# A change to a kernel

A Trainium2 kernel in raw Bass. Each change is traced through the code before it is run; then its result is given, and at the end why.

## The inputs

From the reference program:

~~~python
kernel_name = 'mk_prb_d1_jaxref_r8_335738'
_drawn_inputs = setup_inputs
def setup_inputs(seed: int=0):
    np.random.seed(seed)
    _w = jnp.asarray
    def _L0_attn_setup():
        import jax, jax.numpy as jnp
        import numpy as np
        B, T = (4, 256)
        D_MODEL = 128
        N_HEADS = 8
        HEAD_DIM = 32
        KV_LRANK = 64
        def _orthogonalize_per_head(w):
            chunks = w.reshape(N_HEADS, HEAD_DIM, D_MODEL)
            def ns(m):
                A = m @ m.T
                Bm = 1.5 * jnp.eye(HEAD_DIM, dtype=m.dtype) - 0.5 * A
                return Bm @ m
            return jax.vmap(ns)(chunks).reshape(w.shape)
        key = jax.random.key(seed)
        ks = jax.random.split(key, 6)
        def lin(k, out_dim, in_dim):
            bound = 1.0 / np.sqrt(in_dim)
            return jax.random.uniform(k, (out_dim, in_dim), jnp.float32, -bound, bound)
        Wq = _orthogonalize_per_head(lin(ks[0], N_HEADS * HEAD_DIM, D_MODEL))
        return {'x': jax.random.normal(ks[1], (B, T, D_MODEL), jnp.float32), 'Wq': Wq, 'Wkv_down': lin(ks[2], KV_LRANK, D_MODEL), 'Wk_up': lin(ks[3], N_HEADS * HEAD_DIM, KV_LRANK), 'Wv_up': lin(ks[4], N_HEADS * HEAD_DIM, KV_LRANK), 'Wo': lin(ks[5], D_MODEL, N_HEADS * HEAD_DIM)}
    _L0_attn_in = _L0_attn_setup()
    def _L0_ffn_setup():
        import jax, jax.numpy as jnp
        import numpy as np
        B, T, D, F, E = (4, 256, 128, 512, 8)
        key = jax.random.key(seed)
        k = jax.random.split(key, 7)
        x = jax.random.normal(k[0], (B, T, D), dtype=jnp.float32)
        wr = jax.random.normal(k[1], (D,), dtype=jnp.float32)
        br = jnp.zeros((), dtype=jnp.float32)
        W1 = jax.random.normal(k[2], (E, D, F), dtype=jnp.float32) * 0.02
        b1 = jnp.zeros((E, F), dtype=jnp.float32)
        W2 = jax.random.normal(k[3], (E, F, D), dtype=jnp.float32) * 0.02
        b2 = jnp.zeros((E, D), dtype=jnp.float32)
        return {'x': x, 'wr': wr, 'br': br, 'W1': W1, 'b1': b1, 'W2': W2, 'b2': b2}
    _L0_ffn_in = _L0_ffn_setup()
    _d = {'L0_attn_x': _L0_attn_in['x'], 'L0_attn_Wq': _L0_attn_in['Wq'], 'L0_attn_Wkv_down': _L0_attn_in['Wkv_down'], 'L0_attn_Wk_up': _L0_attn_in['Wk_up'], 'L0_attn_Wv_up': _L0_attn_in['Wv_up'], 'L0_attn_Wo': _L0_attn_in['Wo'], 'L0_ffn_wr': _L0_ffn_in['wr'], 'L0_ffn_br': _L0_ffn_in['br'], 'L0_ffn_W1': _L0_ffn_in['W1'], 'L0_ffn_b1': _L0_ffn_in['b1'], 'L0_ffn_W2': _L0_ffn_in['W2'], 'L0_ffn_b2': _L0_ffn_in['b2']}
    _x0 = _d['L0_attn_x']
    _d['L0_attn_x'] = jax.random.normal(jax.random.fold_in(jax.random.key(seed), 1), (32, 256, 128), dtype=_x0.dtype)
    del _x0
    return _d
def setup_inputs(seed=0):
    import zlib
    import numpy as np
    out = dict(_drawn_inputs(seed))
    spreads = {'L0_ffn_b1': (0.0, 0.8), 'L0_ffn_b2': (0.0, 0.8)}
    factors = {'L0_attn_Wq': 7.008,
     'L0_attn_Wkv_down': 4.32,
     'L0_attn_Wk_up': 6.992,
     'L0_attn_Wv_up': 4.04,
     'L0_attn_Wo': 4.083,
     'L0_ffn_wr': 6.754,
     'L0_ffn_W1': 8.0,
     'L0_ffn_W2': 8.0}
    for name, (base, spread) in spreads.items():
        noise = np.random.default_rng([zlib.crc32(name.encode()), seed]).standard_normal(out[name].shape)
        drawn = base * np.exp(spread * noise) if base else spread * noise
        out[name] = jnp.asarray(drawn.astype(out[name].dtype))
    for name, factor in factors.items():
        out[name] = (out[name] * factor).astype(out[name].dtype)
    return out
~~~

## The kernel

This version passes the check below. Parts that the changes do not touch are left out, as marked.

~~~python
from contextlib import ExitStack
import concourse.bass as bass
from concourse import mybir
P = 128
F32 = mybir.dt.float32
F16 = mybir.dt.float16
I32 = mybir.dt.int32
ALU = mybir.AluOpType
ACT = mybir.ActivationFunctionType
AX = mybir.AxisListType
WS = 16.0
EPS = 1e-5
def attention_moe_block(nc, x, wqT, wkvd, wkupT, wvupT, woT, wr, br, W1, b1T, W2, b2, out):
    B, T, D = x.shape
    HD = 32
    NH = wqT.shape[1] // HD
    R = wkvd.shape[0]
    E, _, F = W1.shape
    NTOK = B * T
    NC = NTOK // P
    SB = 4 * P
    NSB = NTOK // SB
    HG = 4
    NG = NH // HG
    NU = NSB * NG
# ... lines 26 to 36 stand in the diff
    SCALE = float(HD) ** -0.5
    assert T == 2 * P and D == P and SB == 2 * T and FC * P == F and R == 64
# ... lines 39 to 45 stand in the diff
        def sb(name, shape, dt):
            return ctx.enter_context(nc.sbuf_tensor(name, shape, dt))
        def sem(name):
            return ctx.enter_context(nc.semaphore(name))
# ... lines 50 to 59 left out
        vt = sb("vt", [P, 2, 4, NH * HD], F32)
# ... lines 61 to 73 left out
        sel = sb("sel", [P, E, P], F16)
        b1c = sb("b1c", [P, E * FC], F32)
        route = sb("route", [P, 184], F32)
# ... lines 77 to 89 stand in the diff
        wr_f, br_f = prob_f[:, 2176:2177], prob_f[:, 2304:2305]
        wr_i, wr_c, wr_d = prob_f[:, 2180:2181].bitcast(I32), prob_f[:, 2181:2182], prob_f[:, 2182:2183]
        b2_f = prob_f[:, 2432:2432 + D]
        stats = padd_f[:, 0:NC * 6].rearrange("p (c s) -> p c s", s=6)
        lnb = padd_f[:, 384:384 + NC * 6].rearrange("p (s c) -> p s c", c=NC)
        ones16 = padd_f[0:16, 768:768 + SB // 2].bitcast(F16)
# ... lines 96 to 106 stand in the diff
        n_e, nt_e, off_e, iota_e = (route[:, 96 + 8 * i:104 + 8 * i] for i in range(4))
        nt_i = route[:, 128:136].bitcast(I32)
# ... lines 109 to 114 stand in the diff
        h32 = xTl[:, 0:2048].bitcast(F32).rearrange("p (a n) -> p a n", a=2)
# ... lines 116 to 126 left out
        bank = [psum[:, i, :] for i in range(8)]
        sp_small = sem("sp_small")
# ... lines 129 to 143 stand in the diff
        pe_fold = sem("pe_fold")
        dve_ws = sem("dve_ws")
        dve_stat = sem("dve_stat")
        dve_stat2 = sem("dve_stat2")
        dve_var = sem("dve_var")
        dve_ln = sem("dve_ln")
# ... lines 150 to 157 left out
        pe_key = sem("pe_key")
        dve_rank = sem("dve_rank")
        dve_rt = sem("dve_rt")
# ... lines 161 to 166 left out
        dve_ql = sem("dve_ql")
        dve_kl = sem("dve_kl")
        act_v = sem("act_v")
# ... lines 170 to 186 left out
        pool_scat = [sem(f"pool_scat{i}") for i in range(2)]
# ... lines 188 to 193 left out
        dve_fTl = sem("dve_fTl")
        pe_h = sem("pe_h")
        act_h32 = sem("act_h32")
# ... lines 197 to 199 left out
        dve_y = sem("dve_y")
# ... lines 201 to 216 left out
        def _(sp):
# ... lines 218 to 230 left out
                sp.dma_start(dst, src).then_inc(sp_small, 16)
# ... lines 232 to 241 stand in the diff
                    sp.wait_ge(dve_lw, e - EARLY - 1)
                sp.dma_start(lraw[i][:, 0:F], W1[e]).then_inc(sp_lw[i], 16)
                sp.dma_start(lraw[i][:, F:2 * F].rearrange("p (c d) -> p c d", c=FC),
                             W2[e].rearrange("(c p) d -> p c d", p=P)).then_inc(sp_lw[i], 16)
            def store_late(e):
                i = e % 2
                sp.wait_ge(dve_lw, e - EARLY + 1)
# ... lines 249 to 260 stand in the diff
            def load_stack(v, k):
                def part(row, side, src):
# ... lines 263 to 278 left out
            def load_w2(e):
                g = 4 + e // 2
                sp.wait_ge(pool_scat[g % 2], 128 * (g // 2 + 1))
                if e >= EARLY:
# ... lines 283 to 298 stand in the diff
                    load_w2(first + 1)
# ... lines 300 to 324 left out
            def load_group(g):
                sp.dma_start(xs[:, 4 * (g % 2):4 * (g % 2) + 4, :],
# ... lines 327 to 333 stand in the diff
                if t >= NB:
                    sp.wait_ge(act_h32, t - NB + 1)
                sp.dma_start(w1_f[:, t % NB, :], wsplit[bass.ds(e, 1), :, 0:W1E // 2].squeeze(0)).then_inc(sp_w1[t % NB], 16)
            def first_weights():
# ... lines 338 to 344 stand in the diff
                sp.wait_ge(pe_fT, NB - 3)
                load_group(2)
# ... lines 347 to 353 stand in the diff
                        sp.wait_ge(pe_fT, t - 2)
                        load_group((t + 2) // 4)
# ... lines 356 to 383 stand in the diff
                body(it, 0, False, False)
# ... lines 385 to 396 left out
        def _(pool):
            c = [0]
            def step(ins):
                c[0] += 1
                ins.then_inc(pool_const, 1)
                pool.wait_ge(pool_const, c[0])
# ... lines 403 to 410 left out
            step(nc.gpsimd.affine_select(out=earlier, in_=earlier, compare_op=ALU.is_gt, fill=-1.0,
                                         base=0, pattern=[[1, P]], channel_multiplier=-1))
            step(nc.gpsimd.iota(iota_ei, pattern=[[1, E]], base=0, channel_multiplier=0))
# ... lines 414 to 430 stand in the diff
                step(nc.gpsimd.tensor_copy(wr_c, wr_i))
# ... lines 432 to 436 left out
            norm(0)
# ... lines 438 to 459 stand in the diff
                    pool.wait_ge(pool_scat[g % 2], 128 * (g // 2))
                nc.gpsimd.indirect_dma_start(
                    out=xsort, out_offset=bass.IndirectOffsetOnAxis(ap=pos[:, j:j + 1], axis=0),
                    in_=xn_all[:, j, :], in_offset=None).then_inc(pool_scat[g % 2], 16)
            def gather(s, i):
# ... lines 465 to 467 left out
                nc.gpsimd.indirect_dma_start(
                    out=yg[:, s % 2, i, :], out_offset=None, in_=ysort,
                    in_offset=bass.IndirectOffsetOnAxis(ap=pos[:, j:j + 1], axis=0)
                ).then_inc(pool_g[s % 2], 16)
# ... lines 472 to 478 stand in the diff
                        pool.wait_ge(sp_st[par], 16 * NT // 8)
                done = 0
                for n in range(8):
                    bb, h = n // 4, n % 4
                    if u < NU - 2 and n in (1, 3, 5, 6)[:3 + u // (NU // 2)]:
                        pool.wait_ge(act_exp, 8 * u + n + 1)
                        if h == 1 and u > 0:
                            pool.wait_ge(pe_pv, 2 * (u - 1) + bb + 1)
# ... lines 487 to 492 stand in the diff
                        if j < NC:
# ... lines 494 to 497 left out
        def _(act):
            n = [0]
            def cast(dst, src, scale):
                n[0] += 1
                nc.scalar.activation(dst, src, ACT.Copy, scale=scale).then_inc(act_cast, 1)
            def norm(s):
                for ch in (4 * s, 4 * s + 1):
                    ins = nc.scalar.activation(xn_all[:, ch, :], acc[:, ch, :], ACT.Identity,
                                               scale=lnb[:, 3, ch:ch + 1], bias=lnb[:, 4, ch:ch + 1])
                ins.then_inc(act_xn, 1)
            def evac(s):
# ... lines 509 to 520 stand in the diff
                    j = (k + 2) % 4
                    act.wait_ge(sp_stk[j], (v - 2 - j) * 24 + 96)
                nc.scalar.activation(split[:, k % 2, 1, :], bank[b], ACT.Copy,
                                     scale=1.0 / WS).then_inc(act_qh, 1)
            def k_high(v, k, b=7):
# ... lines 526 to 529 left out
                nc.scalar.activation(split[:, k % 2, 2, :], bank[b], ACT.Copy,
# ... lines 531 to 537 stand in the diff
                if not isinstance(v, int) or v >= 4:
                    act.wait_ge(pe_pv, v * 2 - 4 - 2 * (k % 2))
                nc.scalar.activation(vt[:, (k // 2) % 2, 2 * (k % 2):2 * (k % 2) + 2, :].rearrange("p a c -> p (a c)"),
                                     bank[6], ACT.Copy, scale=1.0 / WS).then_inc(act_v, 1)
# ... lines 542 to 557 left out
            def max_T(w, b=4):
# ... lines 559 to 561 left out
                nc.scalar.activation(mT[0:16, :], bank[b][:, 0:64].bitcast(F16)[0:16, :],
                                     ACT.Copy).then_inc(act_mT, 1)
            def late_weights(e):
# ... lines 565 to 578 stand in the diff
                    if qk:
# ... lines 580 to 589 left out
# ... lines 590 to 597 stand in the diff
# ... lines 598 to 610 left out
            act.wait_ge(dve_ln, 1)
            norm(0)
            norm(1)
            norm(2)
# ... lines 615 to 624 stand in the diff
                    cast(b1c[:], b1c[:], WS)
                    cast(b2s[0:E, :], b2_f[0:E, :], WS)
                    cast(b2s[32:32 + E, :], b2_f[32:32 + E, :], WS)
# ... lines 628 to 633 stand in the diff
                    root(2)
# ... lines 635 to 637 left out
                if s == 5:
# ... lines 639 to 660 stand in the diff
                body(it, False, False)
# ... lines 662 to 665 left out
# ... lines 666 to 671 stand in the diff
            V.memset(b2s[:], 0.0).then_inc(dve_set, 1)
            c = [0]
            def step(ins):
                c[0] += 1
                ins.then_inc(dve_keys, 1)
                dve.wait_ge(dve_keys, c[0])
            def statistics(s):
                if s < 4:
                    dve.wait_ge(sp_x0[s], 16)
                else:
                    dve.wait_ge(sp_x[s // 4], 16)
                for ch in range(4 * s, 4 * s + 4):
                    V.bn_stats(stats[:, ch:ch + 1, :], acc[:, ch:ch + 1, :]).then_inc(dve_stat, 1)
            def variance(q):
# ... lines 686 to 695 left out
                V.scalar_tensor_tensor(lnb[:, 1, ch], lnb[:, 2, ch], 1.0 / D, lnb[:, 1, ch],
                                       ALU.mult, ALU.add).then_inc(dve_var, 1)
            def scale_bias(q):
# ... lines 699 to 705 stand in the diff
            def low_T(s):
                dve.wait_ge(act_xTh, s + 1)
                cols = slice(s * SB, (s + 1) * SB)
                V.tensor_tensor(xTl[:, cols], bank[2 + s % 3], xTh[:, cols], ALU.subtract).then_inc(dve_xTl, 1)
# ... lines 710 to 720 left out
            def weight_lows():
                dve.wait_ge(act_cast, 4)
                low(wq_s[:, 1, :], wq_f, wq_s[:, 0, :], WS)
                low(b2s[32:32 + E, :], b2_f[32:32 + E, :], b2s[32:32 + E, :], WS)
# ... lines 725 to 746 stand in the diff
                    V.tensor_tensor_scan(cum.rearrange("p e c -> p (e c)"), place,
                                         bank[5], 0.0, ALU.mult, ALU.add).then_inc(dve_rank, 1)
# ... lines 749 to 760 left out
                if part == 4:
# ... lines 762 to 767 stand in the diff
                if part == 6:
# ... lines 769 to 772 left out
            def tile_experts(part):
                if part == 0:
                    dve.wait_ge(pe_v, 6)
                    step(V.tensor_tensor(cmp, ct_e.unsqueeze(1).broadcast_to([P, 88, E]),
                                         iota_t.unsqueeze(2).broadcast_to([P, 88, E]), ALU.is_le))
                else:
                    step(V.reduce_sum(tsum, cmp, AX.X))
                    step(V.tensor_scalar(tsum, tsum, float(E - 1), None, ALU.min))
                    V.tensor_copy(texp[:], tsum).then_inc(dve_rt, 1)
            def row_max(w, n, k):
                dve.wait_ge(pe_s, 8 * w + n + 1)
                bb, h = n // 4, n % 4
                col = 4 * h + 2 * bb
                if n == 0 and (not isinstance(w, int) or w >= 2):
                    dve.wait_ge(pe_mT, w - 1)
                V.tensor_reduce(negm[:, k % 2, col:col + 2], bank[n % 2].rearrange("p (a c) -> p a c", a=2),
                                AX.X, ALU.max, negate=True).then_inc(dve_max, 1)
# ... lines 790 to 826 left out
            def late_low(e):
                i = e % 2
                dve.wait_ge(act_lw, e - EARLY + 1)
                V.scalar_tensor_tensor(lblk[i][:, :, 1, :], lraw[i].rearrange("p (b n) -> p b n", b=8), WS,
                                       lblk[i][:, :, 0, :], ALU.mult, ALU.subtract).then_inc(dve_lw, 1)
            def body(it, half, first, last):
                for k in range(UPI):
                    u = unit_of(it, k)
                    f = first and k == 0
# ... lines 836 to 857 stand in the diff
# ... lines 858 to 886 left out
            def y_out(t):
                dve.wait_ge(pe_y, t + 1)
                if t % 4 == 0 and t >= 8:
                    dve.wait_ge(sp_st[t // 4 % 2], t // 8 * 16)
                V.reduce_sum(ys[:, t % 8, :], bank[2 + t % 2][:, 0:2 * D].rearrange("p (a d) -> p d a", a=2), AX.X
                             ).then_inc(dve_y, 1)
# ... lines 893 to 903 left out
# ... lines 904 to 917 stand in the diff
                    scale_bias(2)
                    statistics(12)
                if s == 4:
                    k_low(1, 1)
                    q_low(1, 1)
                    statistics(13)
# ... lines 924 to 938 stand in the diff
                body(it, 0, False, False)
            key_add(NU // 2 - 1, 7, 2)
            for t in range(2):
# ... lines 942 to 957 stand in the diff
# ... lines 958 to 965 left out
        def _(pe):
# ... lines 967 to 972 left out
            def proj_q(v, sbv, k, b=6):
                cols, toks = slice(k % 2 * P, (k % 2 + 1) * P), bass.ds(sbv * SB, SB)
                split_mm(bank[b], wq_s[:, 0, cols], wq_s[:, 1, cols], xTh[:, toks], xTl[:, toks]
                         ).then_inc(pe_q, 1)
            def proj_k(v, sbv, k, b=7):
                cols, toks = slice(k % 2 * P, (k % 2 + 1) * P), bass.ds(sbv * SB, SB)
                split_mm(bank[b], wk_s[:, 0, cols], wk_s[:, 1, cols], xTh[:, toks], xTl[:, toks]
                         ).then_inc(pe_k, 1)
# ... lines 981 to 1078 left out
            def body(it, half, first, last):
                for k in range(UPI):
                    u = unit_of(it, k)
                    f = first and k == 0
                    qk = not (last and k >= 1)
                    nxt = not (last and k == 3)
# ... lines 1085 to 1102 stand in the diff
                            mm(bank[5], earlier, oh.rearrange("p e c -> p (e c)"), start=True, stop=True).then_inc(pe_rank, 1)
                        if n == 2 and half == 0 and first and k == 1:
                            pe.wait_ge(dve_rank, 2)
# ... lines 1106 to 1112 stand in the diff
                                pe.wait_ge(dve_acc, it * 2 + k // 2 - 1)
# ... lines 1114 to 1160 left out
            for s in range(3, NSB):
                token_T(s)
                if s == 3:
                    pe.wait_ge(dve_ws, 4)
# ... lines 1165 to 1171 stand in the diff
                    pe.wait_ge(dve_ql, 1)
# ... lines 1173 to 1181 left out
                if s == 14:
                    pe.wait_ge(dve_kl, 3)
                    transpose_max(0, 0, 7)
# ... lines 1185 to 1199 stand in the diff
            pe.wait_ge(dve_rt, 3)
            pe.wait_ge(dve_max, 8 * (NU // 2 - 1) + LEAD + 8)
            tok_T(0)
            tok_T(1)
            values(NU - 1, 3, 1, NU // 2)
# ... lines 1205 to 1223 stand in the diff
            body(NIT - 1, 1, False, True)
# ... lines 1225 to 1261 left out
~~~

## The check

Each version is built for the chip and then run in the instruction-level simulator with its race detector on. The run must end, and the outputs must be finite and agree with the reference within bounds. A version can fail by a data race, a semaphore race, a deadlock, NaN or inf, wrong values, a read of memory that it has not written, or a refusal by the build. The simulator fills memory that was never written with NaN and refuses most reads of bytes that still belong to an earlier tile.

## Change 1, to the kernel above

~~~diff
--- before.py
+++ after.py
@@ -26,11 +26,13 @@
     UPI = 4
     NIT = NU // UPI
     LEAD = 13
-    WSTEP = (6, 8, 10, 12)
+    WSTEP = (8, 10)
     EARLY = len(WSTEP)
-    LATE = 9
+    LATE_AT = {2: 7, 3: 9, 4: 10, 5: 11, 6: 12, 7: 13}
+    LATE = {u: e for e, u in LATE_AT.items()}
     FC = F // P
     NT = NC + E
+    NTC = NT - 1
     NB = 7
     W1E = 2 * F + 8
     WE = W1E + 2 * F
@@ -39,7 +41,7 @@
     assert NT % 4 == 0 and NU % (2 * UPI) == 0
     x_rows = x.rearrange("b t d -> (b t) d")
     out_rows = out.rearrange("b t d -> (b t) d")
-    xsort = nc.dram_tensor("xsort", (NT * P, D), F32).ap()
+    xsort = nc.dram_tensor("xsort", ((NT + 1) * P, D), F32).ap()
     ysort = nc.dram_tensor("ysort", (NT * P, D), F32).ap()
     wsplit = nc.dram_tensor("wsplit", (E, P, WE // 2), F32).ap()
     with ExitStack() as ctx:
@@ -77,13 +79,13 @@
         b2s = sb("b2s", [P, D], F16)
         pos = sb("pos", [P, NC], I32)
         texp = sb("texp", [P, 88], I32)
+        zpos = sb("zpos", [P, E], I32)
         stk_f = stk[:, :, :, :, :].rearrange("p a b c d -> p (a b c d)")
         prob_f = prob[:, :, :, :, :].rearrange("p a b c d -> p (a b c d)")
         padd_f = padd[:, :, :, :].rearrange("p a b c -> p (a b c)")
         wraw = stk_f[:, 12288:16384].bitcast(F32)
-        wstage = [wraw[:, 0:1024], wraw[:, 1024:2048], prob_f[:, 0:1024], prob_f[:, 2560:3584]]
-        wout_f = [stk_f[:, 8192:10240].bitcast(F32), stk_f[:, 10240:12288].bitcast(F32),
-                  vt[:, 1, :, :].rearrange("p a c -> p (a c)")]
+        wstage = [wraw[:, 0:1024], wraw[:, 1024:2048]]
+        wout_f = [prob_f[:, 0:1024], prob_f[:, 2560:3584]]
         wblk = [w.bitcast(F16).rearrange("p (b s n) -> p b s n", b=8, s=2) for w in wout_f]
         wq_f, wkup_f, wvup_f = prob_f[:, 1024:1280], prob_f[0:R, 1280:1536], prob_f[0:R, 1536:1792]
         wkvd_f = prob_f[0:R, 1792:1920]
@@ -96,11 +98,13 @@
         keys, kf, kgt, ef = (padd_f[:, 1024 + 64 * i:1088 + 64 * i] for i in range(4))
         ki = padd_f[:, 1280:1344].bitcast(I32)
         iota_ti = padd_f[:, 1472:1560].bitcast(I32)
+        iota_pi = padd_f[:, 1560:1561].bitcast(I32)
         oT_f = oT[:, :, :, :].rearrange("p a b c -> p (a b c)")
         zero = oT_f[:, 0:1024]
         oh = oT_f[:, 1024:1280].bitcast(F16).rearrange("p (e c) -> p e c", e=E)
         earlier = oT_f[:, 1280:1344].bitcast(F16)
         onesh = oT_f[:, 1344:1408].bitcast(F16)
+        ztile = oT_f[:, 1408:1536]
         cum = oT_f[:, 1536:2048].rearrange("p (e c) -> p e c", e=E)
         place = rinv[:, :, :].rearrange("p a t -> p (a t)")
         ct_e, iota_t, tsum = route[:, 0:8], route[:, 8:96], route[:, 96:184]
@@ -109,6 +113,7 @@
         iota_ei = route[:, 136:144].bitcast(I32)
         upto = route[:, 144:144 + E + 1]
         posf = route[:, 96:160]
+        iota_p, zposf = route[:, 160:161], route[:, 161:161 + E]
         cmp = xTh[:, 0:1408].bitcast(F32).rearrange("p (t e) -> p t e", e=E)
         xs = xTh[:, 0:2048].bitcast(F32).rearrange("p (a n) -> p a n", a=8)
         ys = xTh[:, 2048:4096].bitcast(F32).rearrange("p (a n) -> p a n", a=8)
@@ -129,15 +134,19 @@
         sp_x0 = [sem(f"sp_x0_{i}") for i in range(4)]
         sp_x = [sem(f"sp_x{i}") for i in range(4)]
         sp_zero = sem("sp_zero")
-        sp_w = [sem(f"sp_w{i}") for i in range(4)]
-        sp_ws = [sem(f"sp_ws{i}") for i in range(3)]
+        sp_w = [sem(f"sp_w{i}") for i in range(2)]
+        sp_ws = [sem(f"sp_ws{i}") for i in range(2)]
         sp_wf = sem("sp_wf")
         sp_lw = [sem(f"sp_lw{i}") for i in range(2)]
         sp_ls = [sem(f"sp_ls{i}") for i in range(2)]
         act_lw = sem("act_lw")
         dve_lw = sem("dve_lw")
         pool_const = sem("pool_const")
-        pool_lo = sem("pool_lo")
+        dve_wl = sem("dve_wl")
+        pool_var = sem("pool_var")
+        pool_oh = sem("pool_oh")
+        pool_zero = sem("pool_zero")
+        dve_key = sem("dve_key")
         act_w = sem("act_w")
         act_cast = sem("act_cast")
         dve_set = sem("dve_set")
@@ -232,10 +241,11 @@
             load_x(2)
             load_x(3)
             def load_weights(e):
-                sp.dma_start(wstage[e % 4][:, 0:F], W1[e]).then_inc(sp_w[e % 4], 16)
-                sp.dma_start(wstage[e % 4][:, F:2 * F].rearrange("p (c d) -> p c d", c=FC),
-                             W2[e].rearrange("(c p) d -> p c d", p=P)).then_inc(sp_w[e % 4], 16)
-            zrows = xsort.rearrange("(p n) d -> p (n d)", p=P)
+                sp.dma_start(wstage[e][:, 0:F], W1[e]).then_inc(sp_w[e], 16)
+                sp.dma_start(wstage[e][:, F:2 * F].rearrange("p (c d) -> p c d", c=FC),
+                             W2[e].rearrange("(c p) d -> p c d", p=P)).then_inc(sp_w[e], 16)
+            def store_zeros():
+                sp.dma_start(xsort[NC * P:NT * P, :].rearrange("(p n) d -> p (n d)", p=P), zero).then_inc(sp_zero, 16)
             def load_late(e):
                 i = e % 2
                 if e >= EARLY + 2:
@@ -249,12 +259,9 @@
                 sp.dma_start(wsplit[e, :, 0:F], lout[i][:, 0:F]).then_inc(sp_ls[i], 16)
                 sp.dma_start(wsplit[e, :, W1E // 2:], lout[i][:, F:2 * F]).then_inc(sp_ls[i], 16)
             def store_weights(e):
-                sp.wait_ge(pool_lo, e + 1)
-                sp.dma_start(wsplit[e, :, 0:F], wout_f[e % 3][:, 0:F]).then_inc(sp_ws[e % 3], 16)
-                sp.dma_start(wsplit[e, :, W1E // 2:], wout_f[e % 3][:, F:2 * F]).then_inc(sp_ws[e % 3], 16)
-            def store_zeros(first, count):
-                for i in range(first, first + count):
-                    sp.dma_start(zrows[:, i * 1024:(i + 1) * 1024], zero).then_inc(sp_zero, 16)
+                sp.wait_ge(dve_wl, e + 1)
+                sp.dma_start(wsplit[e, :, 0:F], wout_f[e][:, 0:F]).then_inc(sp_ws[e], 16)
+                sp.dma_start(wsplit[e, :, W1E // 2:], wout_f[e][:, F:2 * F]).then_inc(sp_ws[e], 16)
             def load_max(w, k):
                 sp.wait_ge(act_mT, w + 1)
                 sp.dma_start(stk[96:97, k % 4, 1, :, :], mT[0:16, :]).then_inc(sp_mrow, 16)
@@ -283,16 +290,15 @@
                     sp.wait_ge(sp_ls[e % 2], 32 * ((e - EARLY) // 2 + 1))
                 sp.dma_start(wf32[:, e * F:(e + 1) * F], wsplit[e, :, W1E // 2:]).then_inc(sp_wf, 16)
             def early_weights(u):
-                if u == LATE - 1:
+                if u == 6:
                     for par in range(2):
-                        sp.wait_ge(pool_scat[par], 128 * 2)
-                    load_late(EARLY)
-                    load_late(EARLY + 1)
-                for e in range(EARLY, E):
-                    if u == LATE + 1 + e - EARLY:
-                        store_late(e)
-                        if e + 2 < E:
-                            load_late(e + 2)
+                        sp.wait_ge(pool_scat[par], 128)
+                        load_late(EARLY + par)
+                if u - 1 in LATE:
+                    e = LATE[u - 1]
+                    store_late(e)
+                    if e + 2 < E:
+                        load_late(e + 2)
                 if u in (11, 12, 14):
                     first = {11: 0, 12: 2, 14: 4}[u]
                     load_w2(first)
@@ -327,7 +333,7 @@
                              xsort[4 * P * g:4 * P * (g + 1), :].rearrange("(c p) d -> p c d", p=P)
                              ).then_inc(sp_ld[g % 2], 16)
             def store_group(g):
-                sp.wait_ge(dve_y, 4 * g + 4)
+                sp.wait_ge(dve_y, min(4 * g + 4, NTC))
                 sp.dma_start(ysort[4 * P * g:4 * P * (g + 1), :].rearrange("(c p) d -> p c d", p=P),
                              ys[:, 4 * (g % 2):4 * (g % 2) + 4, :]).then_inc(sp_st[g % 2], 16)
             def load_w1(t, e):
@@ -338,7 +344,7 @@
                 sp.wait_ge(dve_rt, 3)
                 ex.extend(experts_of(0, 8, mybir.EngineType.SP))
                 for i in range(2):
-                    sp.wait_ge(sp_ls[i], 64)
+                    sp.wait_ge(sp_ls[i], 32 * ((E - EARLY) // 2))
                 for t in range(NB):
                     load_w1(t, ex[t])
             def experts():
@@ -347,7 +353,8 @@
                 for t in range(NB, NT):
                     if t % 8 == 0:
                         ex.extend(experts_of(t, 8, mybir.EngineType.SP))
-                    load_w1(t, ex[t])
+                    if t < NTC:
+                        load_w1(t, ex[t])
                     if t % 4 == 0 and t >= 12:
                         store_group(t // 4 - 3)
                     if t % 4 == 2 and t < NT - 2:
@@ -356,28 +363,22 @@
                 for g in range(NT // 4 - 3, NT // 4):
                     store_group(g)
             ex = []
-            for e in range(4):
+            for e in range(EARLY):
                 load_weights(e)
             load_stack(0, 0)
             sp.wait_ge(dve_set, 1)
-            store_zeros(0, 2)
+            store_zeros()
             load_stack(1, 1)
             sp.wait_ge(act_cast, 2)
             sp.dma_start(wsplit[:, :, F:W1E // 2].rearrange("e p c -> p e c"),
                          b1c[:].rearrange("p (e c) -> p e c", e=E)).then_inc(sp_b1, 16)
-            store_zeros(2, 2)
-            for e in range(EARLY):
-                store_weights(e)
-                if e < 3:
-                    store_zeros(4 + e, 1)
-            for i in range(3):
-                sp.wait_ge(sp_ws[i], 32 * len(range(i, EARLY, 3)))
+            load_stack(2, 2)
             sp.wait_ge(pool_const, 8)
             for j in range(4):
                 sp.dma_start(stk[96:97, j, 0, :, :], ones16[4 * j:4 * j + 4, :]).then_inc(sp_ones, 16)
-            load_stack(2, 2)
+            for e in range(EARLY):
+                store_weights(e)
             load_max(0, 0)
-            store_zeros(7, 2)
             sp.wait_ge(sp_b1, 16)
             body(0, 0, True, False)
             for it in range(1, NIT // 2):
@@ -414,17 +415,39 @@
             step(nc.gpsimd.iota(iota_ti, pattern=[[1, 88]], base=-2, channel_multiplier=0))
             step(nc.gpsimd.tensor_copy(iota_e, iota_ei))
             step(nc.gpsimd.tensor_copy(iota_t, iota_ti))
+            step(nc.gpsimd.iota(iota_pi, pattern=[[1, 1]], base=0, channel_multiplier=1))
+            step(nc.gpsimd.tensor_copy(iota_p, iota_pi))
             def norm(s):
                 pool.wait_ge(dve_ln, s // 4 + 1)
                 for ch in (4 * s + 2, 4 * s + 3):
                     ins = nc.gpsimd.tensor_scalar(xn_all[:, ch, :], acc[:, ch, :], lnb[:, 3, ch:ch + 1],
                                                   lnb[:, 4, ch:ch + 1], ALU.mult, ALU.add)
                 ins.then_inc(pool_xn, 1)
-            def weights_low(e):
-                pool.wait_ge(act_w, e + 1)
-                nc.gpsimd.tensor_tensor(
-                    wblk[e % 3][:, :, 1, :], wstage[e % 4].rearrange("p (b n) -> p b n", b=8),
-                    wblk[e % 3][:, :, 0, :], ALU.subtract).then_inc(pool_lo, 1)
+            def variance(q):
+                ch = slice(q * NC // 4, (q + 1) * NC // 4)
+                pool.wait_ge(dve_stat, (q + 1) * NC // 4)
+                me, m2e, mo, m2o = (stats[:, ch, i] for i in (1, 2, 4, 5))
+                TT, TS = nc.gpsimd.tensor_tensor, nc.gpsimd.tensor_scalar
+                step(TT(lnb[:, 0, ch], me, mo, ALU.subtract))
+                step(TT(lnb[:, 1, ch], lnb[:, 0, ch], lnb[:, 0, ch], ALU.mult))
+                step(TT(lnb[:, 5, ch], me, mo, ALU.add))
+                step(TT(lnb[:, 2, ch], m2e, m2o, ALU.add))
+                step(TS(lnb[:, 1, ch], lnb[:, 1, ch], 0.25, EPS, ALU.mult, ALU.add))
+                step(TS(lnb[:, 2, ch], lnb[:, 2, ch], 1.0 / D, None, ALU.mult))
+                step(TS(lnb[:, 0, ch], lnb[:, 5, ch], 0.5, None, ALU.mult))
+                TT(lnb[:, 1, ch], lnb[:, 2, ch], lnb[:, 1, ch], ALU.add).then_inc(pool_var, 1)
+            def expert_ids():
+                pool.wait_ge(dve_key, 1)
+                TT, TS, cast = nc.gpsimd.tensor_tensor, nc.gpsimd.tensor_scalar, nc.gpsimd.tensor_copy
+                step(cast(ki, keys))
+                step(cast(kf, ki))
+                step(TT(kgt, kf, keys, ALU.is_gt))
+                step(TT(kf, kf, kgt, ALU.subtract))
+                step(cast(ki, kf))
+                step(TS(ki, ki, E - 1, None, ALU.bitwise_and))
+                step(cast(ef, ki))
+                TT(oh, ef.unsqueeze(1).broadcast_to([P, E, NC]),
+                   iota_e.unsqueeze(2).broadcast_to([P, E, NC]), ALU.is_equal).then_inc(pool_oh, 1)
             def router_weights():
                 pool.wait_ge(sp_small, 16 * 10)
                 step(nc.gpsimd.tensor_copy(wr_i, wr_f))
@@ -438,22 +461,29 @@
             norm(1)
             norm(2)
             router_weights()
-            for s in range(1, NSB):
-                if s + 2 < NSB:
-                    norm(s + 2)
-                if s in WSTEP:
-                    weights_low(WSTEP.index(s))
-            step(nc.gpsimd.memset(sel[:], 0.0))
-            for base in (0, -32):
-                step(nc.gpsimd.affine_select(out=sel[:], in_=sel[:], compare_op=ALU.not_equal, fill=WS,
-                                             base=base, pattern=[[-1, E], [0, P]], channel_multiplier=1))
+            for s in range(3, NSB):
+                if s in (8, 12):
+                    variance(s // 4)
+                norm(s)
+            expert_ids()
+            def expert_rows():
+                step(nc.gpsimd.memset(sel[:], 0.0))
+                for base in (0, -32):
+                    step(nc.gpsimd.affine_select(out=sel[:], in_=sel[:], compare_op=ALU.not_equal, fill=WS,
+                                                 base=base, pattern=[[-1, E], [0, P]], channel_multiplier=1))
+            def scatter_zeros(e):
+                nc.gpsimd.indirect_dma_start(
+                    out=xsort, out_offset=bass.IndirectOffsetOnAxis(ap=zpos[:, e:e + 1], axis=0),
+                    in_=ztile, in_offset=None).then_inc(pool_zero, 16)
             def hidden_low(t, k):
                 pool.wait_ge(dve_hh, t + 1)
                 nc.gpsimd.tensor_tensor(hl[:, k, :], h32[:, k % 2, :], hh[:, k, :], ALU.subtract).then_inc(pool_hl, 1)
             def hidden_lows():
-                with pool.Fori(0, NT // 4) as it:
+                with pool.Fori(0, NTC // 4) as it:
                     for k in range(4):
                         hidden_low(it * 4 + k, k)
+                for t in range(NTC // 4 * 4, NTC):
+                    hidden_low(t, t % 4)
             def scatter(i):
                 g, j = i // 8, (i + NC // 2) % NC
                 if i % 8 == 0 and g >= 2:
@@ -472,7 +502,7 @@
             for u in range(NU):
                 if u == 2:
                     pool.wait_ge(dve_rt, 2)
-                    pool.wait_ge(sp_zero, 16 * 9)
+                    pool.wait_ge(pool_zero, 16 * E)
                 if u == NU // 2:
                     hidden_lows()
                     for par in range(2):
@@ -487,6 +517,14 @@
                         hs = slice(h - n % 2, h + 1)
                         nc.gpsimd.tensor_tensor(padd[:, bb, hs], prob[:, bb, hs, 0, :], prob[:, bb, hs, 1, :],
                                                 ALU.add).then_inc(pool_add, 1)
+                    if u == 0 and n == 6:
+                        expert_rows()
+                    if u == 1 and n % 2 == 1:
+                        if n == 1:
+                            pool.wait_ge(dve_rt, 1)
+                            pool.wait_ge(sp_zero, 16)
+                        for e in range(n - 1, n + 1):
+                            scatter_zeros(e)
                     if n in (0, 1, 3, 5, 7) and 2 <= u < NU // 2:
                         j = 5 * (u - 2) + done
                         done += 1
@@ -509,12 +547,9 @@
                 act.wait_ge(pe_xT, s + 1)
                 nc.scalar.activation(xTh[:, s * SB:(s + 1) * SB], bank[2 + s % 3], ACT.Copy).then_inc(act_xTh, 1)
             def expert_weights(e):
-                act.wait_ge(sp_w[e % 4], 32 * (e // 4 + 1))
-                if e >= 3:
-                    act.wait_ge(sp_ws[e % 3], 32 * (e // 3))
-                nc.scalar.activation(wblk[e % 3][:, :, 0, :], wstage[e % 4].rearrange("p (b n) -> p b n", b=8),
-                                     ACT.Copy, scale=WS)
-                nc.scalar.activation(wstage[e % 4], wstage[e % 4], ACT.Copy, scale=WS).then_inc(act_w, 1)
+                act.wait_ge(sp_w[e], 32)
+                nc.scalar.activation(wblk[e][:, :, 0, :], wstage[e].rearrange("p (b n) -> p b n", b=8),
+                                     ACT.Copy, scale=WS).then_inc(act_w, 1)
             def q_high(v, k, b=6):
                 act.wait_ge(pe_q, v + 1)
                 if not isinstance(v, int) or v >= 2:
@@ -531,7 +566,10 @@
                                      scale=1.0 / WS).then_inc(act_kh, 1)
             def root(q):
                 cols = slice(q * NC // 4, (q + 1) * NC // 4)
-                act.wait_ge(dve_var, q + 1)
+                if q < 2:
+                    act.wait_ge(dve_var, q + 1)
+                else:
+                    act.wait_ge(pool_var, q - 1)
                 nc.scalar.activation(lnb[:, 2, cols], lnb[:, 1, cols], ACT.Sqrt).then_inc(act_sd, 1)
             def v_copy(v, k):
                 act.wait_ge(pe_v, v + 1)
@@ -565,14 +603,16 @@
                 i = e % 2
                 act.wait_ge(sp_lw[i], 32 * ((e - EARLY) // 2 + 1))
                 if e >= EARLY + 2:
-                    act.wait_ge(sp_ls[i], 32)
+                    act.wait_ge(sp_ls[i], 32 * ((e - EARLY) // 2))
+                else:
+                    act.wait_ge(pool_scat[i], 128 * 2)
                 nc.scalar.activation(lblk[i][:, :, 0, :], lraw[i].rearrange("p (b n) -> p b n", b=8),
                                      ACT.Copy, scale=WS).then_inc(act_lw, 1)
             def body(it, first, last):
                 for k in range(UPI):
                     u = unit_of(it, k)
                     f = first and k == 0
-                    late = isinstance(u, int) and LATE <= u < LATE + E - EARLY
+                    late = LATE.get(u) if isinstance(u, int) else None
                     qk = not (last and k >= 1)
                     nxt = not (last and k == 3)
                     exp(u, 0, f)
@@ -590,8 +630,8 @@
                     exp(u, 4, f)
                     if not f:
                         recip(u * 2 - 1, 1)
-                    if late:
-                        late_weights(EARLY + u - LATE)
+                    if late is not None:
+                        late_weights(late)
                     exp(u, 5, f)
                     exp(u, 6, f)
                     if nxt:
@@ -615,10 +655,7 @@
             root(1)
             for s in range(NSB):
                 evac(s)
-                if s + 3 < NSB:
-                    act.wait_ge(dve_ln, (s + 3) // 4 + 1)
-                    norm(s + 3)
-                if s == 1:
+                if s == 0:
                     act.wait_ge(sp_small, 16 * 10)
                     act.wait_ge(dve_set, 1)
                     cast(wq_s[:, 0, :], wq_f, WS)
@@ -628,6 +665,9 @@
                     act.wait_ge(pe_fold, 1)
                     cast(wk_s[:, 0, :], bank[6][:, 0:256], WS)
                     cast(wv_s[:, 0, :], bank[6][:, 256:512], WS)
+                if s + 3 < NSB:
+                    act.wait_ge(dve_ln, (s + 3) // 4 + 1)
+                    norm(s + 3)
                 if s == 3:
                     k_high(0, 0)
                     q_high(0, 0)
@@ -639,22 +679,22 @@
                     v_copy(0, 0)
                 if s == 6:
                     k_high(2, 2)
-                    root(3)
                 if s == 7:
                     q_high(2, 2)
-                if s == 15:
+                    root(3)
+                    nc.scalar.preload_act_table_set("natural_log_exp_and_others")
+                if s == 14:
                     max_T(0, 7)
                 if s in WSTEP:
                     expert_weights(WSTEP.index(s))
-            nc.scalar.preload_act_table_set("natural_log_exp_and_others")
-            act.wait_ge(pool_lo, EARLY)
-            act.wait_ge(sp_ws[2], 32 * len(range(2, EARLY, 3)))
+            for e in range(EARLY):
+                act.wait_ge(sp_ws[e], 32)
             body(0, True, False)
             for it in range(1, NIT // 2):
                 body(it, False, False)
             for bb in range(2):
                 recip(NU - 2 + bb, bb)
-            for t in range(NT):
+            for t in range(NTC):
                 hidden_out(t)
             body(NIT // 2, True, False)
             with act.Fori(NIT // 2 + 1, NIT - 1) as it:
@@ -666,6 +706,7 @@
         def _(dve):
             V = nc.vector
             V.memset(zero, 0.0)
+            V.memset(ztile, 0.0)
             V.memset(upto[:, 0:1], 0.0)
             V.memset(negm[:], 0.0)
             V.memset(place, 1.0)
@@ -699,7 +740,10 @@
                 ch = slice(q * NC // 4, (q + 1) * NC // 4)
                 dve.wait_ge(act_sd, q + 1)
                 step(V.reciprocal(lnb[:, 3, ch], lnb[:, 2, ch]))
-                dve.wait_ge(dve_var, q + 1)
+                if q < 2:
+                    dve.wait_ge(dve_var, q + 1)
+                else:
+                    dve.wait_ge(pool_var, q - 1)
                 V.scalar_tensor_tensor(lnb[:, 4, ch], lnb[:, 0, ch], -1.0, lnb[:, 3, ch],
                                        ALU.mult, ALU.mult).then_inc(dve_ln, 1)
                 dve.wait_ge(dve_ln, q + 1)
@@ -725,22 +769,14 @@
                 dve.wait_ge(act_cast, 6)
                 low(wk_s[:, 1, :], bank[6][:, 0:256], wk_s[:, 0, :], WS)
                 low(wv_s[:, 1, :], bank[6][:, 256:512], wv_s[:, 0, :], WS)
-            def expert_ids(part):
-                if part == 0:
-                    dve.wait_ge(pool_const, 13)
-                    dve.wait_ge(pe_key, NSB)
-                    step(V.reduce_sum(keys, bank[5][:, 0:6 * NC].rearrange("p (c s) -> p c s", s=6), AX.X))
-                    step(V.tensor_scalar(keys, keys, 1.0 / WS, br_f, ALU.mult, ALU.add))
-                    step(V.tensor_copy(ki, keys))
-                    step(V.tensor_copy(kf, ki))
-                    step(V.tensor_tensor(kgt, kf, keys, ALU.is_gt))
-                else:
-                    step(V.tensor_tensor(kf, kf, kgt, ALU.subtract))
-                    step(V.tensor_copy(ki, kf))
-                    step(V.tensor_scalar(ki, ki, E - 1, None, ALU.bitwise_and))
-                    step(V.tensor_copy(ef, ki))
-                    V.tensor_tensor(oh, ef.unsqueeze(1).broadcast_to([P, E, NC]),
-                                    iota_e.unsqueeze(2).broadcast_to([P, E, NC]), ALU.is_equal).then_inc(dve_rt, 1)
+            def router_keys():
+                dve.wait_ge(pe_key, NSB)
+                step(V.reduce_sum(keys, bank[5][:, 0:6 * NC].rearrange("p (c s) -> p c s", s=6), AX.X))
+                V.tensor_scalar(keys, keys, 1.0 / WS, br_f, ALU.mult, ALU.add).then_inc(dve_key, 1)
+            def weights_low(e):
+                dve.wait_ge(act_w, e + 1)
+                V.scalar_tensor_tensor(wblk[e][:, :, 1, :], wstage[e].rearrange("p (b n) -> p b n", b=8), WS,
+                                       wblk[e][:, :, 0, :], ALU.mult, ALU.subtract).then_inc(dve_wl, 1)
             def ranks(part):
                 if part == 0:
                     dve.wait_ge(pe_rank, 1)
@@ -762,6 +798,8 @@
                     step(V.tensor_tensor_scan(ct_e, ones[:, 0:E], nt_e, 0.0, ALU.mult, ALU.add))
                     step(V.tensor_tensor(off_e, ct_e, nt_e, ALU.subtract))
                     step(V.scalar_tensor_tensor(off_e, off_e, float(P), upto[:, 0:E], ALU.mult, ALU.subtract))
+                    step(V.scalar_tensor_tensor(zposf, off_e, iota_p, upto[:, 1:E + 1], ALU.add, ALU.add))
+                    V.tensor_copy(zpos[:], zposf).then_inc(dve_rt, 1)
                 if part == 5:
                     dve.wait_ge(dve_rank, 2)
                     step(V.tensor_tensor(cum, cum, off_e.unsqueeze(2).broadcast_to([P, E, NC]), ALU.add))
@@ -836,22 +874,21 @@
                     qk = not (last and k >= 1)
                     for n in range(8):
                         w, wn = (n + LEAD) // 8, (n + LEAD) % 8
-                        if not (last and k + w > 3):
+                        if not (last and k + w > 3) and not (f and half == 1 and n < 2):
                             row_max(u + w, wn, k + w)
-                        if f and half == 0:
-                            if n < 2:
-                                expert_ids(n)
-                            if n >= 4 and n < 7:
-                                ranks(n - 4)
-                        if first and half == 0 and k == 1 and 1 <= n < 6:
-                            ranks(n + 2)
+                        if f and half == 0 and n >= 4:
+                            ranks((0, 1, 3, 2)[n - 4])
+                        if first and half == 0 and k == 1 and n in (0, 1, 4, 6):
+                            ranks({0: 4, 1: 5, 4: 6, 6: 7}[n])
                         if half == 0 and isinstance(u, int):
-                            if LATE <= u < LATE + E - EARLY and n == 6:
-                                late_low(EARLY + u - LATE)
-                            if u in (7, 8) and n == 6:
-                                tile_experts(u - 7)
+                            if u in LATE and n == 6:
+                                late_low(LATE[u])
+                            if u in (6, 8) and n == 6:
+                                tile_experts(u // 2 - 3)
                             if u == 1 and n == 2:
-                                dve.wait_ge(sp_zero, 16 * 9)
+                                dve.wait_ge(sp_zero, 16)
+                            if u == 3 and n == 2:
+                                dve.wait_ge(pool_zero, 16 * E)
                         if n == 0 and not f and not (last and k == 3):
                             key_add(u - 1, 7, 2 - half)
                         if last and k >= 2 and n > 0:
@@ -904,14 +941,10 @@
             for s in range(NSB):
                 low_T(s)
                 if s == 0:
-                    statistics(8)
-                    statistics(9)
-                if s == 1:
                     weight_lows()
-                    statistics(10)
-                if s == 2:
-                    statistics(11)
-                    variance(2)
+                if s in (1, 2):
+                    statistics(2 * s + 6)
+                    statistics(2 * s + 7)
                 if s == 3:
                     k_low(0, 0)
                     q_low(0, 0)
@@ -924,15 +957,20 @@
                 if s == 5:
                     statistics(14)
                     statistics(15)
-                    variance(3)
                 if 6 <= s < 14:
                     row_max(0, s - 6, 0)
+                if s >= 14:
+                    row_max(1, s - 14, 1)
                 if s == 6:
                     k_low(2, 2)
                 if s == 7:
                     q_low(2, 2)
+                if s == 8:
                     scale_bias(3)
-            for n in range(LEAD - 8):
+                if s in WSTEP:
+                    weights_low(WSTEP.index(s))
+            router_keys()
+            for n in range(2, LEAD - 8):
                 row_max(1, n, 1)
             body(0, 0, True, False)
             for it in range(1, NIT // 2):
@@ -942,16 +980,17 @@
                 tok_high(t)
                 tok_low(t)
             finish_unit(NU // 2 - 1)
-            for t in range(NT):
-                if t + 2 < NT:
+            for t in range(NTC):
+                if t + 2 < NTC:
                     tok_high(t + 2)
                 hid_high(t)
-                if t + 2 < NT:
+                if t + 2 < NTC:
                     tok_low(t + 2)
                 if t >= 2:
                     y_out(t - 2)
-            y_out(NT - 2)
-            y_out(NT - 1)
+            for i in range(2):
+                row_max(NU // 2 + 1, LEAD - 8 + i, NU // 2 + 1)
+                y_out(NTC - 2 + i)
             body(NIT // 2, 1, True, False)
             with dve.Fori(NIT // 2 + 1, NIT - 1) as it:
                 body(it, 1, False, False)
@@ -1085,18 +1124,19 @@
                     sbu = it * 2 + k // 2
                     kdone = u + 4 if qk else (it + 1) * UPI
                     for n in range(8):
-                        if n == 0 and qk:
+                        seam = f and half == 1
+                        if n == 0 and qk and not seam:
                             pe.wait_ge(act_v, u + 1)
                             if f:
                                 pe.wait_ge(dve_ql, u + 3)
                             proj_q(u + 3, it * 2 + (k + 3) // 2, k + 3)
                         w, wn = (n + LEAD) // 8, (n + LEAD) % 8
-                        if not (last and k + w > 3):
+                        if not (last and k + w > 3) and not (seam and n < 2):
                             scores(u + w, wn, k + w, it + (k + w) // 4)
                         if not (f and half == 0 and n < 2):
                             scores_T(u, n, k)
                         if f and half == 0 and n == 3:
-                            pe.wait_ge(dve_rt, 1)
+                            pe.wait_ge(pool_oh, 1)
                             mm(bank[5], onesh, oh.rearrange("p e c -> p (e c)"), start=True, stop=True).then_inc(pe_rank, 1)
                         if f and half == 0 and n == 5:
                             pe.wait_ge(dve_rank, 1)
@@ -1106,7 +1146,7 @@
                         if n == 2 and not f:
                             values(u * 2 - 1, k + 3, 1, it * 2 + (k + 1) // 2 * 2)
                             sums(u - 1, 1, last and k == 3, half)
-                        if n == 1 and qk:
+                        if n == 1 and qk and not seam:
                             if f:
                                 pe.wait_ge(dve_kl, u + 3)
                             elif half == 1 or not first:
@@ -1165,7 +1205,7 @@
                     pe.wait_ge(dve_xTl, 1)
                     proj_k(0, 0, 0)
                     proj_q(0, 0, 0)
-                    pe.wait_ge(pool_const, 19)
+                    pe.wait_ge(pool_const, 21)
                 if s == 4:
                     pe.wait_ge(dve_kl, 1)
                     proj_k(1, 0, 1)
@@ -1185,15 +1225,15 @@
                 token_keys(s - 3)
                 if 5 <= s < 13:
                     scores(0, s - 5, 0, 0)
+                if s >= 13:
+                    scores(1, s - 13, 1, 0)
             for s in range(NSB - 3, NSB):
                 token_keys(s)
-            for n in range(2):
+            for n in range(3, LEAD - 8):
                 scores(1, n, 1, 0)
             pe.wait_ge(sp_ones, 64)
             for n in range(2):
                 scores_T(0, n, 0)
-            for n in range(2, LEAD - 8):
-                scores(1, n, 1, 0)
             body(0, 0, True, False)
             with pe.Fori(1, NIT // 2) as it:
                 body(it, 0, False, False)
@@ -1205,19 +1245,31 @@
             sums(NU // 2 - 1, 1, False, 0)
             hidden(0)
             ex = []
-            for t in range(NT):
+            for t in range(NTC):
                 ex += experts_of(t, 1, mybir.EngineType.PE)
-                if t + 2 < NT:
+                if t + 2 < NTC:
                     tok_T(t + 2)
-                if t + 1 < NT:
+                if t + 1 < NTC:
                     hidden(t + 1)
                 if t == 2:
                     pe.wait_ge(sp_wf, 16 * E)
                 if t >= 2:
                     output(t - 2, ex[t - 2])
-            output(NT - 2, ex[NT - 2])
-            output(NT - 1, ex[NT - 1])
-            pe.wait_ge(dve_y, NT)
+            u = NU // 2
+            pe.wait_ge(act_v, u + 1)
+            pe.wait_ge(dve_ql, u + 3)
+            pe.wait_ge(act_h32, NTC - 2)
+            proj_q(u + 3, (u + 3) // 2, u + 3)
+            pe.wait_ge(dve_fTl, NTC - 1)
+            scores(u + 1, LEAD - 8, u + 1, (u + 1) // 4)
+            output(NTC - 2, ex[NTC - 2])
+            pe.wait_ge(dve_fTl, NTC)
+            scores(u + 1, LEAD - 7, u + 1, (u + 1) // 4)
+            output(NTC - 1, ex[NTC - 1])
+            pe.wait_ge(dve_kl, u + 3)
+            pe.wait_ge(act_h32, NTC - 1)
+            proj_k(u + 3, (u + 3) // 2, u + 3)
+            pe.wait_ge(dve_y, NTC)
             body(NIT // 2, 1, True, False)
             with pe.Fori(NIT // 2 + 1, NIT - 1) as it:
                 body(it, 1, False, False)
~~~

### Trace

1. The diff, hunk by hunk.
   - Constants: WSTEP=(8,10), so EARLY=2. LATE becomes a map. NTC=71 (NT=72).
   - `xsort` gains one tile of rows.
   - `zpos` is added. `wstage` shrinks to the two halves of `wraw`, and `wout_f` moves from `stk_f`/`vt` to `prob_f`.
   - New views: `iota_pi`, `ztile`, `iota_p`, `zposf`.
   - Semaphores: `pool_lo` goes; `dve_wl`, `pool_var`, `pool_oh`, `pool_zero`, `dve_key` come.
   - SP: one zero store; late loads gated per parity; group stores capped at NTC; the prologue is reordered.
   - Pool: variance(2), variance(3), expert ids, zero scatters, and a 71-tile hidden loop.
   - ACT: `expert_weights` does one activation; the `sp_ws` waits are replaced.
   - DVE: `weights_low`, `router_keys`, ranks in new slots.
   - PE: the seam between the expert loop and the second half is hoisted.

2. Tile count. The 8192 tokens make 64 tiles. Eight experts each round up by less than one tile, and the sum is whole, so the total is at most 71. NTC=71 is enough. `store_group(17)` waits for min(72,71)=71, which `y_out` reaches.

3. Zero rows. `store_zeros` now covers rows 8192 to 9215, which is 1024 rows × 128 = 128 partitions × 1024 floats, the shape of `zero`. `zposf` is off_e + p + upto[e+1], that is, start + count + p. Its largest value is 71·128+127 = 9215, inside 9344 rows. Spill into the next expert's rows is overwritten later: Pool waits `pool_zero` for 16·E before the first token scatter at u=2. The zero scatters follow `pool.wait_ge(sp_zero, 16)`. Those orders hold.

4. `ztile` is oT_f 1408:1536, between `onesh` (ending at 1408) and `cum` (from 1536). DVE waits `pool_zero` 128 at u=3, n=2. One superblock is two units × 512 floats, so the second half of oT belongs to units 2 and 3. The evacuation lines are left out, but the placement mirrors the `sp_zero` wait at u=1 for the first half.

5. `pool_const` counts. The old total that PE awaited was 19; two iota steps make 21, and router_weights still precedes variance(2). DVE's removed `pool_const` 13 wait: are iota_t and iota_p still ordered before DVE reads them? Pool issues `pool_oh` after those steps, each with its own wait; PE waits `pool_oh` and increments `pe_rank`, and DVE waits `pe_rank` in ranks(0). That chain covers them.

6. Pool variance. `pool.wait_ge(dve_stat, 48)` at s=8 needs statistics 0 to 11, which DVE issues by s=2. `lnb` has six rows, so index 5 exists. `root(2)` waits `pool_var` 1 and `scale_bias(2)` follows act_sd. But ACT's root(2) stands at its own early s, while Pool reaches variance(2) only after norm(7): does norm(7) need dve_ln 3? It needs s//4+1 = 2. There is no cycle.

7. Expert ids on Pool: casts, is_gt, subtract, a bitwise_and on int32, and is_equal, all in SBUF. The Trainium skill does not say that a bitwise tensor_scalar is barred from GpSimd. This stays an open risk, not a finding.

8. The weight staging. `wraw = stk_f[:, 12288:16384]`, and `wstage = [wraw[:, 0:1024], wraw[:, 1024:2048]]`. `load_weights(0)` DMAs W1[0] into wstage[0][:, 0:512] and W2[0] into columns 512 to 1023. ACT reads wstage[0] in `expert_weights(0)` at s=8 after `act.wait_ge(sp_w[e], 32)`; DVE reads it again in `weights_low(0)` after `act_w` 1. wstage[0] is stk_f f16 elements 12288 to 14335 on all 128 partitions.

9. Who else writes those bytes? The SP prologue has `sp.dma_start(stk[96:97, j, 0, :, :], ones16[4 * j:4 * j + 4, :])` for j=0 to 3. `ones16` is 256 floats viewed as 512 f16, so each DMA moves 4×512 = 2048 elements, and c·d is 2048. With four slots and two sides, one slot is 4096 f16 elements, which agrees with 12288 being slot 3. So j=3 writes stk_f[96, 12288:14336]: exactly partition 96 of wstage[0].

10. Was this ordered before? The old prologue ran `store_weights` for every early expert, then waited on every `sp_ws[i]`, and only then reached the ones DMAs. `store_weights(e)` waited `pool_lo`, so all staging reads were over. The removed block took those waits with it. The new order is:
    ```
    load_stack(2, 2)
    sp.wait_ge(pool_const, 8)
    for j in range(4): ... ones
    for e in range(EARLY): store_weights(e)
    ```
    The first `dve_wl` wait now follows the ones DMAs.

11. Does some earlier wait on SP order them anyway? `pool_const` 8 is met by Pool's constant steps, long before s=8. `act_cast` 2 comes from ACT's casts, now at s=0. `dve_set` is a memset. `load_stack(2,2)` has its own lines left out; its source is the split of unit 2, produced by k_high/k_low(2,2) at s=6 and q_high/q_low(2,2) at s=7. On both ACT and DVE these precede `expert_weights(0)` and `weights_low(0)` at s=8, so the completion of unit 2's split says nothing about the staging reads. SP never waits `sp_w[0]` either.

12. Consequence: the ones DMA into partition 96 can overlap ACT's read at s=8 and DVE's read after it. Row 96 of W1[0] and W2[0]'s staged row may become f16 ones read as fp32. For a race detector the conflict is there whichever lands first.

13. The other placements. `wout_f` in prob_f 0:1024 and 2560:3584 avoids b2_f (2432:2560) and wq (1024 up). ACT waits `sp_ws[e]` 32 for both before body(0) writes prob, which closes that overlay.

14. Late weights: SP waits `pool_scat[par]` 128 at u=6 before load_late, and late_weights(2), (3) wait 256, matching groups 0 to 3. For e=4, `sp_ls` 32·((4-2)//2)=32; for e=6, 64. first_weights waits 32·3=96 per parity, i.e. three experts × two stores × 16. The counts agree.

15. Seam on PE: proj_q and two scores are hoisted before the last outputs, with waits on act_h32 69, dve_fTl 70 and 71. DVE's two row_max calls sit before the two last y_out, matching the order of scores and output. No cycle shows.

16. Weighing. The overlay in steps 8 to 12 occurs in the prologue, before the seam or the zero scatters, and holds on every schedule, because the only waits ahead of the ones DMAs concern other data. The one reservation is the left-out body of `load_stack`. Wrong expert-0 weights would follow, but an unordered access pair should be reported first. The forecast is a data race on stk slot 3, partition 96.

Verdict before the run: it fails with a data race (chance of passing: 10 in 100).

### Result

The version was refused by the build.

~~~text
AssertionError: tensor_tensor on nc.gpsimd: is_gt with in0 dt.float32, in1 dt.float32 and out dt.float32 has no Pool-engine datapath: with a floating-point out the Pool engine runs only pow, or add, subtract and mult on floating-point inputs (neuron-cc: NCC_IBIR766 "the Pool engine only supports pow/add/subtract/mult for float TensorTensor", or NCC_IXCG966 / NCC_IXCG083 when in0 is a 32- or 64-bit integer); use nc.vector.tensor_tensor
  line 1311, in kernel: attention_moe_block(nc, *args, out)
  line 397, in attention_moe_block: @block.gpsimd
  line 468, in _: expert_ids()
  line 444, in expert_ids: step(TT(kgt, kf, keys, ALU.is_gt))
~~~

## Trying a fix

The build stops in Pool's new `expert_ids` at `step(TT(kgt, kf, keys, ALU.is_gt))`: with a float output, Pool's tensor_tensor runs only pow, add, subtract and mult. The closing `is_equal` into fp16 `oh` breaks the same rule; the int32 `bitwise_and` between them is step 7's open risk. The change set this off by moving the whole chain from DVE. The repair puts the comparisons on DVE. Pool keeps the two casts and signals `pool_oh`; DVE finishes the chain, so two handoffs suffice, and raises `dve_key` to 2 for PE. `pool_oh` also orders Pool's iotas before DVE. The refusal hid step 11's fault: the j=3 ones DMA meets `wstage[0]` unordered. Issuing the ones DMAs after `store_weights`, hence after `dve_wl` 2, closes that.

~~~diff
--- before.py
+++ after.py
@@ -374,9 +374,9 @@
                          b1c[:].rearrange("p (e c) -> p e c", e=E)).then_inc(sp_b1, 16)
             load_stack(2, 2)
+            for e in range(EARLY):
+                store_weights(e)
             sp.wait_ge(pool_const, 8)
             for j in range(4):
                 sp.dma_start(stk[96:97, j, 0, :, :], ones16[4 * j:4 * j + 4, :]).then_inc(sp_ones, 16)
-            for e in range(EARLY):
-                store_weights(e)
             load_max(0, 0)
             sp.wait_ge(sp_b1, 16)
@@ -439,14 +439,6 @@
             def expert_ids():
                 pool.wait_ge(dve_key, 1)
-                TT, TS, cast = nc.gpsimd.tensor_tensor, nc.gpsimd.tensor_scalar, nc.gpsimd.tensor_copy
-                step(cast(ki, keys))
-                step(cast(kf, ki))
-                step(TT(kgt, kf, keys, ALU.is_gt))
-                step(TT(kf, kf, kgt, ALU.subtract))
-                step(cast(ki, kf))
-                step(TS(ki, ki, E - 1, None, ALU.bitwise_and))
-                step(cast(ef, ki))
-                TT(oh, ef.unsqueeze(1).broadcast_to([P, E, NC]),
-                   iota_e.unsqueeze(2).broadcast_to([P, E, NC]), ALU.is_equal).then_inc(pool_oh, 1)
+                step(nc.gpsimd.tensor_copy(ki, keys))
+                nc.gpsimd.tensor_copy(kf, ki).then_inc(pool_oh, 1)
             def router_weights():
                 pool.wait_ge(sp_small, 16 * 10)
@@ -774,4 +766,13 @@
                 step(V.reduce_sum(keys, bank[5][:, 0:6 * NC].rearrange("p (c s) -> p c s", s=6), AX.X))
                 V.tensor_scalar(keys, keys, 1.0 / WS, br_f, ALU.mult, ALU.add).then_inc(dve_key, 1)
+            def expert_ids():
+                dve.wait_ge(pool_oh, 1)
+                step(V.tensor_tensor(kgt, kf, keys, ALU.is_gt))
+                step(V.tensor_tensor(kf, kf, kgt, ALU.subtract))
+                step(V.tensor_copy(ki, kf))
+                step(V.tensor_scalar(ki, ki, E - 1, None, ALU.bitwise_and))
+                step(V.tensor_copy(ef, ki))
+                V.tensor_tensor(oh, ef.unsqueeze(1).broadcast_to([P, E, NC]),
+                                iota_e.unsqueeze(2).broadcast_to([P, E, NC]), ALU.is_equal).then_inc(dve_key, 1)
             def weights_low(e):
                 dve.wait_ge(act_w, e + 1)
@@ -973,4 +974,5 @@
             for n in range(2, LEAD - 8):
                 row_max(1, n, 1)
+            expert_ids()
             body(0, 0, True, False)
             for it in range(1, NIT // 2):
@@ -1137,5 +1139,5 @@
                             scores_T(u, n, k)
                         if f and half == 0 and n == 3:
-                            pe.wait_ge(pool_oh, 1)
+                            pe.wait_ge(dve_key, 2)
                             mm(bank[5], onesh, oh.rearrange("p e c -> p (e c)"), start=True, stop=True).then_inc(pe_rank, 1)
                         if f and half == 0 and n == 5:
~~~

Pool keeps only casts in this chain, and DVE runs comparisons that the passing kernel already ran there. PE waits for `dve_key` 2 before it counts `oh`; that increment follows Pool's own wait through `pool_oh`. The moved ones DMAs still precede PE's `sp_ones` wait, and no wait cycle appears. No buffer grows. The remaining risk is a further fault in the zero scatters, the late weights or the seam, where left-out lines count, so passing is about even. Chance of passing: 54 in 100.

The patched version passed the check.

The run confirms that the build accepts the version and that it passes the check; it was not run on a chip. The patch cures the refusal of `is_gt`; no run tried `is_equal` or the int32 `bitwise_and` on Pool. It gives back most of `expert_ids` to DVE; Pool keeps two casts. Change 1 had not moved the whole chain: the reduction and scaling of `keys` stayed on DVE in `router_keys`. No run tested the moved ones DMAs alone, so the race they answer is not proven by a run, and the body of `load_stack`, which could hold a further wait, is left out. That hunk also orders more than needed: only `j` = 3 touches `wstage[0]`, yet all four DMAs now wait.

## Why change 1 failed

What Pool accepts depends on the operation together with the dtypes of its inputs and output. The list for `tensor_tensor` comes from the build's message. Before the change the `is_gt` and `is_equal` lines stood as `V.tensor_tensor(...)` on DVE, which ran them in the passing kernel. The `TT` lines of `variance`, traced earlier in the same block, stay within the list and raised no objection.

On a chip. The build refuses this version, so no program exists and nothing reaches a chip.

The trace in hindsight. Step 7 missed the refusal. It listed "casts, is_gt, subtract, a bitwise_and on int32, and is_equal", then asked only about the bitwise operation and left even that open. Comparison with a floating-point output was assumed legal on Pool without being examined. The printed Pool `tensor_tensor` lines that the change leaves in place, for `padd` and `hl`, use only add and subtract. That made the two comparisons new `tensor_tensor` operations for that engine, to be held against the builder's Pool rule.

Steps 8 to 12 name a second fault, and the recount agrees: 4 × 512 = 2048 elements, the row of `wstage[0]`, with no printed wait on its readers. No run showed it, since the build stopped first. For the same reason step 16 and the verdict were wrong about the kind of failure: the check builds a version before it simulates it, so the unordered pair could not be reported first. Step 3's 9215 is a safe bound, not the largest value: at most 7·127 padding rows stand before the last expert's, so the index stays at or below 8192 + 889 + 127 = 9208. The patched version lacks that pair: its ones DMAs follow `store_weights(e)`, whose `dve_wl` wait follows `act_w` and both reads.

To carry over. When a block of tensor operations moves from the Vector engine to Pool, check each operation together with its input and output dtypes against what Pool accepts. For a floating-point-output `tensor_tensor`, the message allows only pow, or add, subtract and mult on float inputs, so comparisons such as `is_gt` are refused.
